# A change to a kernel

A Trainium2 kernel in raw Bass. Each change is traced through the code before it is run; then its result is given, and at the end why.

## The inputs

The reference program's inputs, by name, type and shape:

~~~text
x: float32 [6250, 256]
src: int32 [106250]
dst: int32 [106250]
edge_attr_16: float32 [106250, 16]
edge_attr_4: float32 [106250, 4]
edge_attr_64: float32 [106250, 64]
L0_gnn_W_up0: float32 [64, 64]
L0_gnn_W_up1: float32 [64, 64]
L0_gnn_M1: float32 [16, 64]
L0_gnn_M2: float32 [64, 64]
L0_gnn_M3: float32 [64, 64]
L0_gnn_M4: float32 [64, 256]
L0_gnn_W_lin0: float32 [64, 64]
L0_gnn_W_lin1: float32 [64, 64]
L0_gnn_Wsc0: float32 [64, 64]
L0_gnn_Wsc1: float32 [64, 64]
L0_gnn_Wc0: float32 [64, 5]
L0_gnn_Wc1: float32 [64, 4]
L0_gnn_WB0: float32 [64, 64]
L0_gnn_WB1: float32 [64, 64]
L0_gnn_gamma0: float32 [64]
L0_gnn_beta0: float32 [64]
L0_gnn_gamma1: float32 [64]
L1_gnn_W_src: float32 [256, 256]
L1_gnn_gamma: float32 [256]
L1_gnn_beta: float32 [256]
L2_gnn_W: float32 [256, 256]
L2_gnn_W_e: float32 [64, 256]
L2_gnn_att_src: float32 [8, 32]
L2_gnn_att_dst: float32 [8, 32]
L2_gnn_att_edge: float32 [8, 32]
L2_gnn_bias: float32 [256]
L2_gnn_gamma: float32 [256]
L2_gnn_beta: float32 [256]
L3_gnn_W: float32 [256, 256]
L3_gnn_att_src: float32 [8, 32]
L3_gnn_att_dst: float32 [8, 32]
L3_gnn_bias: float32 [256]
L3_gnn_gamma: float32 [256]
L3_gnn_beta: float32 [256]
~~~

## The kernel

This version passes the check below. Parts that the changes do not touch are left out, as marked.

~~~python
from contextlib import ExitStack
import numpy as np
import concourse.bass as bass
from concourse import mybir
F32 = mybir.dt.float32
BF16 = mybir.dt.bfloat16
I32 = mybir.dt.int32
ALU = mybir.AluOpType
ACT = mybir.ActivationFunctionType
AX = mybir.AxisListType
DVE = mybir.EngineType.DVE
PE = mybir.EngineType.PE
ds = bass.ds
P = 128
N, E, D = 6250, 106250, 256
NT = 49
# ... lines 17 to 21 left out
ST = ET + NT
Z = 7
SP_ = Z * P
C = 64
H, CH = 8, 32
HW = CH + 1
TW = H * HW
G = 7
NG = NT // G
FAR = 1.0e6
PAD = 1 << 20
LOW = -1.0e38
EPS = 1e-5
U = 16
NB = ST // U
U2 = 8
# ... lines 38 to 44 stand in the diff
HD = 2 * HQ * (U + 1) + P + 1
KP = U + 16
class Count:
    def __init__(self, sem):
        self.sem, self.base, self.n = sem, 0, 0
    def inc(self, ins, by=1):
        ins.then_inc(self.sem, by)
        self.n += by
        return ins
    def value(self):
        return self.base + self.n
    def set(self, base):
        self.base, self.n = base, 0
def scope(nc, sems, gathers=()):
    es = ExitStack()
    got = {s: es.enter_context(nc.semaphore(s)) for s in sems}
# ... lines 61 to 107 left out
def later(i):
    return not isinstance(i, int) or i > 0
def known(eng, value):
    return value if isinstance(value, int) else eng.lower_val(value)
def reach(eng, sem, value):
    if not isinstance(value, int) or value > 0:
# ... lines 114 to 116 left out
def tiles(ap):
    return ap.rearrange("(t p) f -> p t f", p=P)
def wide(t):
    return t.rearrange("p a d -> p (a d)")
class Projection:
    names = ["w", "fold", "st", "ag", "ep", "sq", "rc", "h", "tr", "ht", "mm", "o", "st0", "st1", "kp", "sum", "sc"]
    def __init__(self, nc, k, tag, s, es, outputs, width, split=False, att=None, self_score=False):
        self.nc, self.k, self.outputs, self.split, self.att, self.self_score = nc, k, outputs, split, att, self_score
        self.S = {n: s[tag + n] for n in self.names}
# ... lines 126 to 151 left out
    def moments(self, v, t):
        nc, S, b = self.nc, self.S, t % 2
        for g in range(G):
            ins = nc.vector.bn_stats(self.raw[:, g, :], self.k.x[:, t * G + g, :])
        ins.then_inc(S["st"], 1)
        v.wait_ge(S["st"], t + 1)
# ... lines 158 to 166 left out
        nc, S, k, at = self.nc, self.S, self.k, slice(t * G, (t + 1) * G)
# ... lines 168 to 172 left out
    def work(self, a, n):
        nc, S, k = self.nc, self.S, self.k
# ... lines 175 to 177 left out
        sc, sh = k.rstd[:, n:n + 1], k.shift[:, n:n + 1]
        if self.split:
            nc.scalar.activation(hv[:, 0:C], xv[:, 0:C], ACT.Relu, bias=sh, scale=sc)
            nc.scalar.activation(hv[:, C:D].rearrange("p (x c) -> p x c", x=3),
                                 xv[:, C:D].rearrange("p (c x) -> p x c", x=3), ACT.Relu, bias=sh, scale=sc
                                 ).then_inc(S["h"], 1)
        else:
            nc.scalar.activation(hv, xv, ACT.Relu, bias=sh, scale=sc).then_inc(S["h"], 1)
# ... lines 186 to 195 left out
        to, of = self.hT[:, n % 2, :, :].rearrange("p q c -> p (q c)"), self.psT[:, n % 2, 0:2 * P]
# ... lines 197 to 213 left out
        nc, S, t = self.nc, self.S, n // G
# ... lines 215 to 227 left out
    def store(self, eng, t):
        eng.wait_ge(self.S["o"], (t + 1) * G)
        for table, off, wd in self.outputs:
            eng.dma_start(tiles(table[t * G * P:(t + 1) * G * P, :]), self.o[:, t % 2, :, off:off + wd]
# ... lines 232 to 236 left out
        nc, S, w = self.nc, self.S, self.w
# ... lines 238 to 253 left out
                                   ).then_inc(self.S["kp"], 1)
    def scores(self, v):
        nc, k, c, rest = self.nc, self.k, Count(self.S["sc"]), self.rest
        def step(ins):
            c.inc(ins)
            v.wait_ge(c.sem, c.value())
        v.wait_ge(self.S["kp"], NG)
        a_dst = self.kept[:, :, 0:H]
        step(nc.vector.tensor_copy(k.recv[:, :, 0:H], a_dst))
        step(nc.vector.tensor_tensor(rest[:, 0], a_dst, k.recv[:, :, 0:H], ALU.subtract))
        step(nc.vector.tensor_copy(k.recv[:, :, H:2 * H], rest[:, 0]))
        step(nc.vector.tensor_tensor(rest[:, 1], rest[:, 0], k.recv[:, :, H:2 * H], ALU.subtract))
        step(nc.vector.tensor_copy(k.recv[:, :, 2 * H:3 * H], rest[:, 1]))
        if self.self_score:
            step(nc.vector.tensor_tensor(rest[:, 0], a_dst, self.kept[:, :, H:2 * H], ALU.add))
            step(nc.vector.scalar_tensor_tensor(out=k.own[:, :, :], in0=rest[:, 0], scalar=0.2, in1=rest[:, 0],
# ... lines 270 to 276 stand in the diff
    with es:
        S = {n: s["prep_" + n] for n in names + soft}
        def sb(name, shape, dt=F32):
            return es.enter_context(nc.sbuf_tensor("prep_" + name, shape, dt))
        dstn = sb("dstn", [83, 10, P], I32)
        lastf = sb("lastf", [83, 10])
        zero = sb("zero", [1, P])
        pad = sb("pad", [1, P], I32)
        neg = sb("neg", [1, 1], I32)
        thri = sb("thri", [P, NT], I32)
        thr = sb("thr", [P, NT])
        onei = sb("onei", [P, NT], I32)
        ones1 = sb("ones1", [P, NT])
        svi = sb("svi", [P, Z], I32)
        sv = sb("sv", [P, Z])
        ioti = sb("ioti", [P, P], I32)
# ... lines 293 to 312 left out
        run = sb("run", [P, 2, Z, P])
# ... lines 314 to 323 left out
        ct = sb("ct", [NB, 1])
        heads = sb("heads", [NB, HD])
        usew = sb("usew", [NB, P])
        whole = sb("whole", [P, Z], I32)
# ... lines 328 to 335 left out
        def _(sp):
# ... lines 337 to 339 left out
            for off in (0, 2):
                if off:
                    sp.wait_ge(S["pa"], 32)
                for lo, hi in ((1, 817), (817, FT)):
                    e0 = lo * P - 1 + off
                    sp.dma_start(k.dst_tab[lo:hi, off:off + P], k.dst[e0:e0 + (hi - lo) * P].rearrange("(t p) -> t p", p=P)
                                 ).then_inc(S["pd" if off else "pa"], 16)
# ... lines 347 to 355 left out
            for t_, ap in zip(tail, (k.rbf, k.sh)):
                sp.dma_start(t_[:, :], ap[FT * P:E, :].rearrange("e f -> (e f)").partition_broadcast(P)).then_inc(S["tl"], 16)
            sp.wait_ge(S["sc"], 2)
            sp.dma_start(k.dst_rows.rearrange("(m q) p -> q m p", q=P), relb[:, :, :]).then_inc(S["st"], 16)
# ... lines 360 to 362 left out
            sp.dma_start(row[:, :], k.meta[0:1]).then_inc(S["ml"], 16)
            sp.dma_start(nextp[:, 0:Z - 1], k.meta[1, 1:1 + (Z - 1) * P].rearrange("(m q) -> q m", q=P),
                         allow_slow_non_contiguous=True).then_inc(S["nx"], 16)
            sp.dma_start(nextp[0:P - 1, Z - 1:Z], k.meta[1, (Z - 1) * P + 1:SP_].rearrange("(m q) -> q m", q=P - 1),
                         allow_slow_non_contiguous=True).then_inc(S["nx"], 16)
            for a in range(3):
                sp.dma_start(by[:, a, :], k.meta[1 + a, 0:ST].rearrange("(b u) -> b u", u=U)).then_inc(S["hd"], 16)
            sp.dma_start(lastp[1:NB, :], k.meta[2, 0:ST].rearrange("(b u) -> b u", u=U)[0:NB - 1, U - 1:U],
                         allow_slow_non_contiguous=True).then_inc(S["hd"], 16)
            sp.wait_ge(S["sl"], 6)
            sp.dma_start(k.lines.rearrange("(m q) f -> q m f", q=P), lines[:, :, :]).then_inc(S["st"], 16)
# ... lines 374 to 376 left out
            for a in (3, 4):
                sp.dma_start(by[:, a, :], k.meta[1 + a, 0:ST].rearrange("(b u) -> b u", u=U)).then_inc(S["hd"], 16)
            sp.wait_ge(S["cv"], 4)
            sp.dma_start(k.heads, heads[:, :]).then_inc(S["st"], 16)
            sp.wait_ge(S["st"], 16 * 3)
            pj.stored(sp)
        @block.gpsimd
        def _(g):
# ... lines 385 to 405 left out
            for m in range(Z):
                at = bass.IndirectOffsetOnAxis(ap=ti[:, m:m + 1], axis=0)
                g.indirect_dma_start(dsti[:, m, :], None, k.dst_tab, at).then_inc(S["gd"], 16)
            for m in range(Z):
                at = bass.IndirectOffsetOnAxis(ap=ti[:, m:m + 1], axis=0)
                g.indirect_dma_start(srci[:, m, :], None, k.src_tab, at).then_inc(S["gr"], 16)
            def put(m):
                b = m % 3
                g.wait_ge(S[f"g{b}"], 32 * (m // 3 + 1))
                if m == Z - 1:
                    g.wait_ge(S["fx"], 2)
                g.dma_start(k.rbf_steps[m * P:(m + 1) * P, :], extra[b][:, :]).then_inc(S[f"e{b}"], 16)
                g.dma_start(k.sh_steps[m * P:(m + 1) * P, :], extrs[b][:, :]).then_inc(S[f"e{b}"], 16)
            for m in range(Z):
                b = m % 3
                at = bass.IndirectOffsetOnAxis(ap=whole[:, m:m + 1], axis=0)
                if m >= 3:
                    g.wait_ge(S[f"e{b}"], 32 * (m // 3))
                if m >= 2:
                    g.wait_ge(pj.S["o"], (m - 1) * G)
                for to, ap in ((extra, k.rbf), (extrs, k.sh)):
                    g.indirect_dma_start(to[b][:, :], None, ap[0:FT * P, :].rearrange("(t p) f -> t (p f)", p=P), at
                                         ).then_inc(S[f"g{b}"], 16)
                if m >= 1:
                    put(m - 1)
            put(Z - 1)
            for b in range(3):
# ... lines 433 to 439 stand in the diff
            pj.load(a, load_weights)
            pj.root(a, 0)
            pj.root(a, 1)
            for n in range(NT + 2):
                if n < NT:
                    pj.work(a, n)
                if n >= 2:
                    pj.evacuate(a, n - 2)
                    if (n - 2) % G == G - 1:
                        pj.store(a, (n - 2) // G)
                if n % G == 3 and 2 <= n // G + 1 < NG:
                    pj.root(a, n // G + 1)
        @block.tensor
        def _(pe):
            def turned():
                pe.wait_ge(S["gs"], 1)
                for m in range(Z):
                    nc.tensor.transpose(ps[m // 4][:, m % 4 * P:(m % 4 + 1) * P], srcf[:, m, :], k.ident[:, :])
                pe.wait_ge(S["sc"], 1)
                for m in range(Z):
                    nc.tensor.transpose(ps[2 + m // 4][:, m % 4 * P:(m % 4 + 1) * P], rel[:, m, :], k.ident[:, :])
                pe.wait_ge(S["mt"], 1)
                nc.tensor.transpose(ps[1][0:4 * Z, 3 * P:4 * P], meta[:, :, :].rearrange("p a m -> p (a m)"),
                                    k.ident[:, :]).then_inc(S["tr"], 1)
            def turned2():
                pe.wait_ge(S["mt"], 2)
                nc.tensor.transpose(ps[0][0:2 * Z, 0:P], meta2[:, :, :].rearrange("p a m -> p (a m)"), k.ident[:, :]
                                    ).then_inc(S["tr"], 1)
            def turned3():
                pe.wait_ge(S["ct"], 2)
                nc.tensor.transpose(ps[2][0:1, 0:NB], ct[:, :], k.ident[0:NB, 0:NB])
                nc.tensor.transpose(ps[2][:, 64:64 + NB], usew[:, :], k.ident[0:NB, 0:NB]).then_inc(S["tr"], 1)
            pe.wait_ge(S["pool"], 10)
# ... lines 473 to 485 stand in the diff
                    turned3()
        @block.vector
        def _(v):
            c = Count(S["v"])
            def step(ins):
                c.inc(ins)
                v.wait_ge(c.sem, c.value())
            def each(t, n, m):
                return t.unsqueeze(n).broadcast_to(m)
            def project(n0, n1):
                for n in range(n0, n1):
# ... lines 497 to 503 stand in the diff
            v.wait_ge(S["pool"], 9)
            c.inc(nc.vector.tensor_copy(thr[:, :], thri[:, :]))
            c.inc(nc.vector.tensor_copy(ones1[:, :], onei[:, :]))
            c.inc(nc.vector.tensor_copy(sv[:, :], svi[:, :]))
            c.inc(nc.vector.tensor_copy(k.iota[:, :], ioti[:, :]))
            c.inc(nc.vector.tensor_copy(k.lane[:, :], pi[:, :]))
            v.wait_ge(S["ld"], 32)
            step(nc.vector.tensor_copy(lastf[:, :], dstn[:, :, P - 1]))
            step(nc.vector.tensor_tensor(cmp[:, :, :], each(lastf[:, :], 1, [83, NT, 10]),
                                         each(thr[0:83, :], 2, [83, NT, 10]), ALU.is_lt))
            nc.vector.tensor_reduce(cnt[:, :], cmp[:, :, :], AX.X, ALU.add).then_inc(S["cnt"], 1)
            v.wait_ge(S["c"], 1)
            step(nc.vector.tensor_tensor(pos[:, :], ps[0][:, 0:NT], ones1[:, :], ALU.add))
            step(nc.vector.tensor_tensor(big[:, :, :], each(sv[:, :], 2, [P, Z, NT]), each(pos[:, :], 1, [P, Z, NT]),
                                         ALU.is_gt))
            step(nc.vector.tensor_reduce(xs[:, :], big[:, :, :], AX.X, ALU.add))
            step(nc.vector.tensor_tensor(big[:, :, :], each(sv[:, :], 2, [P, Z, NT]), each(pos[:, :], 1, [P, Z, NT]),
                                         ALU.is_equal))
            step(nc.vector.tensor_reduce(ise[:, :], big[:, :, :], AX.X, ALU.add))
            step(nc.vector.tensor_tensor(tf[:, :], sv[:, :], xs[:, :], ALU.subtract))
            step(nc.vector.tensor_tensor(tf[:, :], tf[:, :], ise[:, :], ALU.subtract))
            nc.vector.tensor_scalar(whole[:, :], tf[:, :], float(FT - 1), None, ALU.min)
# ... lines 526 to 535 stand in the diff
                                         each(thr[:, 1:NT], 1, [P, Z, NT - 1]), ALU.is_ge))
            step(nc.vector.tensor_reduce(jm[:, :], big[:, :, 1:NT], AX.X, ALU.add))
            step(nc.vector.scalar_tensor_tensor(out=use[:, :], in0=xs[:, :], scalar=float(P), in1=dstf[:, :, 1],
                                                op0=ALU.mult, op1=ALU.is_le))
            step(nc.vector.tensor_tensor(use[:, :], use[:, :], ise[:, :], ALU.mult))
            step(nc.vector.tensor_tensor(base[:, :], xs[:, :], jm[:, :], ALU.subtract))
            step(nc.vector.tensor_tensor(base[:, :], base[:, :], ise[:, :], ALU.mult))
            step(nc.vector.tensor_tensor(jm[:, :], base[:, :], jm[:, :], ALU.add))
            step(nc.vector.tensor_scalar(base[:, :], jm[:, :], float(P), None, ALU.mult))
            step(nc.vector.scalar_tensor_tensor(out=base[:, :], in0=use[:, :], scalar=FAR, in1=base[:, :],
                                                op0=ALU.mult, op1=ALU.add))
            nc.vector.tensor_tensor(rel[:, :, :], dstf[:, :, 1:P + 1], each(base[:, :], 2, [P, Z, P]), ALU.subtract
                                    ).then_inc(S["sc"], 1)
            v.wait_ge(S["sc"], 1)
            nc.vector.tensor_copy(relb[:, :, :], rel[:, :, :]).then_inc(S["sc"], 1)
            v.wait_ge(S["gr"], 16 * Z)
            nc.vector.tensor_copy(srcf[:, :, :], srci[:, :, :]).then_inc(S["gs"], 1)
            step(nc.vector.tensor_tensor(npen[:, :, 0:P], dstf[:, :, 1:P + 1], dstf[:, :, 0:P], ALU.not_equal))
            step(nc.vector.tensor_scalar(base[:, :], use[:, :], LOW, -LOW, ALU.mult, ALU.add))
            step(nc.vector.tensor_tensor(npen[:, :, 0:P], npen[:, :, 0:P], each(base[:, :], 2, [P, Z, P]), ALU.mult))
            c.inc(nc.vector.tensor_copy(meta[:, 0, :], jm[:, :]))
            c.inc(nc.vector.tensor_scalar(meta[:, 1, :], npen[:, :, 0], -1.0, None, ALU.mult))
            c.inc(nc.vector.tensor_copy(meta[:, 2, :], dstf[:, :, P]))
            step(nc.vector.tensor_scalar(meta[:, 3, :], use[:, :], LOW, None, ALU.mult))
            v.sem_inc(S["mt"], 1)
            v.wait_ge(S["tr"], 1)
            nc.vector.tensor_copy(metaT[:, :], ps[1][0:4 * Z, 3 * P:4 * P]).then_inc(S["me"], 1)
            c.inc(nc.vector.tensor_copy(k.src_of[:, 0:4 * P], ps[0][:, 0:4 * P]))
# ... lines 564 to 570 stand in the diff
            step(nc.vector.tensor_scalar(npen[:, :, P], nextp[:, :], -1.0, None, ALU.mult))
            for m in range(Z):
                c.inc(nc.vector.tensor_tensor_scan(run[:, 0, m, :], none[:, :], npen[:, m, 0:P], 0.0, ALU.add, ALU.max))
                c.inc(nc.vector.tensor_tensor_scan(run[:, 1, m, :][:, ::-1], none[:, :], npen[:, m, 1:P + 1][:, ::-1], 0.0,
                                                   ALU.add, ALU.max))
                project(SECOND + m, SECOND + m + 1)
            v.wait_ge(c.sem, c.value())
            nc.vector.tensor_scalar(lines[:, :, 0:P + 1], npen[:, :, :], -1.0, None, ALU.mult).then_inc(S["sl"], 1)
            project(SECOND + Z, SECOND + Z + 1)
            for a in range(2):
                nc.vector.tensor_scalar(lines[:, :, P + 1 + a * P:P + 1 + (a + 1) * P], run[:, a, :, :], -1.0, None,
                                        ALU.mult).then_inc(S["sl"], 1)
                project(SECOND + Z + 1 + a, SECOND + Z + 2 + a)
            nc.vector.tensor_scalar(meta2[:, 0, :], run[:, 0, :, P - 1], -1.0, None, ALU.mult).then_inc(S["sl"], 1)
            nc.vector.tensor_scalar(meta2[:, 1, :], run[:, 1, :, 0], -1.0, None, ALU.mult).then_inc(S["sl"], 1)
            nc.vector.tensor_tensor(lines[:, :, 3 * P + 1:LW], dstf[:, :, 1:P + 1], dstf[:, :, 2:P + 2], ALU.not_equal
                                    ).then_inc(S["sl"], 1)
            project(SECOND + Z + 3, SECOND + Z + 4)
            v.wait_ge(S["sl"], 6)
# ... lines 590 to 592 left out
            project(FOURTH, THIRD)
            K = U + 1
            nc.vector.memset(heads[:, 0:2 * HQ * K], LOW).then_inc(S["ct"], 1)
            v.wait_ge(S["hd"], 16 * 6)
            v.wait_ge(S["ct"], 1)
            for a in range(2):
                rows_ = heads[:, a * HQ * K:(a + 1) * HQ * K].rearrange("b (h u) -> b h u", u=K)
                nc.vector.tensor_copy(rows_[:, :, 1 - a:K - a], each(by[:, 3 + a, :], 1, [NB, HQ, U])).then_inc(S["cv"], 1)
            step(nc.vector.tensor_tensor(big2[:, 1:NT], lastp[:, :].broadcast_to([NB, NT - 1]), thr[0:NB, 1:NT], ALU.is_ge))
            step(nc.vector.tensor_reduce(ct[:, :], big2[:, 1:NT], AX.X, ALU.add))
            step(nc.vector.scalar_tensor_tensor(out=lastp[:, :], in0=ct[:, :], scalar=-float(P), in1=lastp[:, :],
                                                op0=ALU.mult, op1=ALU.add))
            nc.vector.tensor_scalar(heads[:, 2 * HQ * K:2 * HQ * K + P], k.iota[0:NB, :], lastp[:, 0:1], None,
                                    ALU.is_equal).then_inc(S["cv"], 1)
            nc.vector.tensor_scalar(heads[:, HD - 1:HD], by[:, 0, 0:1], -1.0, None, ALU.is_ge).then_inc(S["cv"], 1)
            step(nc.vector.tensor_copy(usew[:, :].rearrange("b (h u) -> b h u", u=U), each(by[:, 2, :], 1, [NB, H, U])))
            v.sem_inc(S["ct"], 1)
            v.wait_ge(S["tr"], 3)
            nt = k.node_of[:, :].rearrange("o (b u) -> o b u", u=KP)
            c.inc(nc.vector.tensor_copy(nt[:, :, 0:U], row[:, 0:ST].rearrange("o (b u) -> o b u", u=U)))
# ... lines 613 to 619 stand in the diff
                last = to[(Z - 1) % 3][:, 0:n]
# ... lines 621 to 626 stand in the diff
        pj = Projection(nc, k, tag, s, es, outputs, width, att=att, self_score=self_score)
        S = pj.S
        block = es.enter_context(nc.Block())
        @block.sync
        def _(sp):
            pj.load(sp, load_weights)
            for t in range(NG):
                pj.store(sp, t)
            pj.stored(sp)
        @block.scalar
        def _(a):
            pj.root(a, 0)
            for n in range(NT + 2):
                if n < NT:
                    pj.work(a, n)
                if n >= 2:
# ... lines 643 to 674 left out
def aggregate(nc, k, tag, w_e, att_edge):
# ... lines 676 to 678 left out
    with es:
        S = {n: s[tag + n] for n in names + ["gat0", "gat1", "gat2", "gat3"]}
# ... lines 681 to 685 left out
        Q = U2 // 2
        HALF = W // 2
        NF = (ET + EU - 1) // EU
        idx = [sb(f"idx{b}", [P, U2], I32) for b in range(4)]
        rows = [sb(f"rows{b}", [P, U2, W]) for b in range(4)]
        sel = [sb(f"sel{b}", [P, U2, P]) for b in range(4)]
# ... lines 692 to 703 left out
        i_sem, r_sem = [S[f"idx{b}"] for b in range(4)], [S[f"gat{b}"] for b in range(4)]
        per = 16 * U2
        AGE = 4
        def eras(eng, body):
            for t in range(AGE):
                body(t, t, 0, True)
            with eng.Fori(1, (NF - 1) // AGE) as i:
                for c in range(AGE):
                    body(i * AGE + c, c, i, True)
            for t in range((NF - 1) // AGE * AGE, NB2):
                body(t, t % AGE, t // AGE, t < NF)
        def turns(c, i):
            return i * (AGE // 4) + c // 4
        @block.sync
        def _(sp):
            for o in (0, 1):
                sp.dma_start(we[o * C:(o + 1) * C, :], w_e).then_inc(S["w"], 16)
            sp.dma_start(av[:, :], att_edge.rearrange("h c -> (h c)").partition_broadcast(P)).then_inc(S["w"], 16)
            def load(t, c, i, left):
                b, n = c % 4, turns(c, i)
                if later(n):
                    sp.wait_ge(r_sem[b], n * per)
                sp.dma_start(idx[b][:, :], k.src_of[:, ds(t * U2, U2)]).then_inc(i_sem[b], 16)
                if left and later(n):
                    sp.wait_ge(S["ha"], t - 3)
                if left and not (isinstance(t, int) and t == NF - 1):
                    sp.dma_start(f[b][:, :, :], tiles(k.attr[ds(t * (EU * P), EU * P), :])).then_inc(f_sem[b], 16)
                elif left:
                    whole = FT - t * EU
                    sp.dma_start(f[b][:, 0:whole, :], tiles(k.attr[t * EU * P:FT * P, :])).then_inc(f_sem[b], 16)
                    sp.dma_start(f[b][0:LE, whole, :], k.attr[FT * P:E, :]).then_inc(f_sem[b], 16)
            eras(sp, load)
        @block.gpsimd
# ... lines 737 to 750 stand in the diff
        def _(pe):
            def turn(t, b, n):
                pe.wait_ge(f_sem[b], n * 16 + (32 if isinstance(t, int) and t == NF - 1 else 16))
                reach(pe, S["fe"], t)
                for j in range(EU // 2):
                    nc.tensor.transpose(psF[:, j * P:(j + 1) * P],
                                        f[b][:, 2 * j:2 * j + 2, :].rearrange("p u f -> p (u f)"), k.ident[:, :])
            def attribute(t, b):
                pe.wait_ge(S["fe"], t + 1)
                reach(pe, S["ev"], t)
                return nc.tensor.matmul(psS[:, :], V[:, :], fT[:, b, :], start=True, stop=True)
            def sums(t, b, half):
                reach(pe, S["acc"], t * U2 + Q * (half - 1))
                to = psA[:, half]
                for n in range(Q):
# ... lines 766 to 773 left out
            def multiply(t, c, i, left):
# ... lines 775 to 781 left out
                if not isinstance(t, int) or 1 <= t <= NF:
# ... lines 783 to 788 left out
        def _(a):
# ... lines 790 to 793 left out
            def result(t, b, n):
                a.wait_ge(S["hb"], t + 2)
                if later(n):
# ... lines 797 to 800 left out
                a.dma_start(k.edge_tab[ds(t * EU, EU), :].rearrange("(n r) (h e) -> (r h) n e", r=2, h=H),
                            res[:, b, :, :]).then_inc(e_sem[b], 16)
            def one_hot(t, b):
                reach(a, S["hb"], t - 3)
                for u in range(U2):
                    ins = nc.scalar.activation(sel[b][:, u, :], k.iota[:, :], ACT.Abs, bias=k.dst_in[:, ds(t * U2 + u, 1)],
# ... lines 807 to 811 left out
            def body(t, c, i, left):
                if left:
                    leave(t, c % 4, turns(c, i))
                if not (isinstance(t, int) and t >= NB2 - 2):
                    one_hot(t + 2, (c + 2) % 4)
                if not isinstance(t, int) or 1 <= t <= NF:
# ... lines 818 to 824 left out
        def _(v):
# ... lines 826 to 838 left out
            def add(t, c, i, left):
                _, at = nc.values_load_multi_w_load_instructions(
                    k.node_tile[0:1, ds(t * U2, U2)], engines=[DVE], min_val=0, max_val=NT - 1,
                    skip_runtime_bounds_check_because="made in prepare() from counts of at most NT - 1")
                for half in range(2):
                    v.wait_ge(S["hb" if half else "ha"], t + 1)
                    of = psA[:, half]
                    for n in range(Q):
                        u = half * Q + n
                        ready = known(v, t * U2 + u)
                        to = wide(k.acc[:, ds(at[u], 1), :])
# ... lines 850 to 854 left out
                        if u == 0 and isinstance(t, int) and t == 0:
# ... lines 856 to 863 left out
def convolve(nc, k, tag):
# ... lines 865 to 868 left out
    QB = UC // 2
    EC = QB * P
    with es:
        S = {n: s[tag + n] for n in names + gats}
# ... lines 873 to 876 left out
        idx = [sb(f"idx{b}", [P, UC], I32) for b in range(2)]
        rbf = [sb(f"rbf{b}", [P, UC, 16]) for b in range(2)]
        sh = [sb(f"sh{b}", [P, UC, 4]) for b in range(2)]
        rows = [sb(f"rows{b}", [P, 2, 4, D]) for b in range(2)]
        sel = [sb(f"sel{b}", [P, UC, P]) for b in range(2)]
# ... lines 882 to 896 left out
        i_sem = [S["idx0"], S["idx1"]]
        g_sem = [[S["gat00"], S["gat01"]], [S["gat10"], S["gat11"]]]
        lr_sem, ls_sem = [S["lr0"], S["lr1"]], [S["ls0"], S["ls1"]]
        def batches(eng, body):
            for t in range(2):
                body(t, t % 2, t // 2)
            with eng.Fori(1, NBC // 2 - 3) as i:
                for b in range(2):
                    body(i * 2 + b, b, i)
            for t in range(NBC - 6, NBC):
                body(t, t % 2, t // 2)
        def is_one(t):
            return not isinstance(t, int) or t < NBC
        def place(n):
            return n % 2 * 2 + n // 2
        def rbf_load(eng, t, b):
            eng.dma_start(rbf[b][:, :, :], k.rbf_steps[ds(t * UC, UC), :].rearrange("t (e f) -> e t f", f=16)
                          ).then_inc(lr_sem[b], 16)
        @block.sync
        def _(sp):
            for b in range(2):
                sp.dma_start(idx[b][:, :], k.src_of[:, b * UC:(b + 1) * UC]).then_inc(i_sem[b], 16)
                rbf_load(sp, b, b)
            sp.wait_ge(S["wf"], 3)
            for n in range(UC):
                sp.dma_start(m1[n * 16:(n + 1) * 16, n // 2, n % 2 * C:(n % 2 + 1) * C], k.w["M1"]).then_inc(S["w"], 16)
            def load(t, b, i):
                if later(i):
                    for m in range(2):
                        sp.wait_ge(g_sem[b][m], i * 64)
                    sp.dma_start(idx[b][:, :], k.src_of[:, ds(t * UC, UC)]).then_inc(i_sem[b], 16)
                if later(i):
                    sp.wait_ge(S["sk"], (t - 1) * 2)
                sp.dma_start(sh[b][:, :, :], k.sh_steps[ds(t * UC, UC), :].rearrange("t (e f) -> e t f", f=4)
                             ).then_inc(ls_sem[b], 16)
            pairs(sp, NBC, load)
        @block.gpsimd
        def _(g):
# ... lines 935 to 941 stand in the diff
                        g.wait_ge(S["tp"], t * 2 + (m - 1))
# ... lines 943 to 949 stand in the diff
        def _(a):
            def stage(q, t, b):
                n, free = (("rt", "m1"), ("m1", "m2"), ("m2", "m3"), ("m3", None))[q]
                a.wait_ge(S[n], t + 1)
                if free is not None:
                    reach(a, S[free], t - 1)
                else:
                    reach(a, S["tp"], (t - 1) * 2)
                to = (rT, r1, r2, r3)[q][b]
                nc.scalar.activation(to[:, :], psM[:, b, 0:P] if q == 0 else psM[:, b, :],
                                     ACT.Copy if q == 0 else ACT.Silu).then_inc(S[("rx", "a1", "a2", "a3")[q]], 1)
            def spread(t, b, i, m):
                if m == 0:
                    a.wait_ge(ls_sem[b], i * 16 + 16)
                a.wait_ge(g_sem[b][m], i * 64 + 64)
# ... lines 965 to 984 left out
            for t in range(2):
                stage(0, t, t)
                rbf_load(a, t + 2, t)
# ... lines 988 to 991 left out
            rbf_load(a, 4, 0)
# ... lines 993 to 995 left out
            def body(t, b, i):
# ... lines 997 to 999 left out
                if is_one(t + 3):
                    stage(0, t + 3, 1 - b)
                    if is_one(t + 5):
                        rbf_load(a, t + 5, 1 - b)
# ... lines 1004 to 1014 left out
        def _(pe):
            pe.wait_ge(S["w"], 16 * (UC + 6))
# ... lines 1017 to 1043 left out
            def multiply(t, b, m):
                pe.wait_ge(S["msg"], t * 2 + (m + 1))
                pe.wait_ge(S["sel"], t + 1)
                for q in range(2):
                    reach(pe, S["acc"], t * UC + (4 * m + 2 * q - 2))
# ... lines 1049 to 1086 left out
        def _(v):
            nc.vector.memset(k.acc[:, :, 0:D], 0.0).then_inc(S["cl"], 1)
            v.wait_ge(S["w"], 16 * (UC + 6))
            inv3 = float(1.0 / np.sqrt(np.float32(3.0)))
            nc.vector.tensor_scalar(m4[:, 3 * C:], m4[:, 3 * C:], inv3, None, ALU.mult).then_inc(S["wf"], 1)
            def select(t, b, i):
                reach(v, S["mm"], (t - 1) * 4)
                nc.vector.tensor_tensor(sel[b][:, :, :], k.iota[:, :].unsqueeze(1).broadcast_to([P, UC, P]),
                                        k.dst_in[:, ds(t * UC, UC)].unsqueeze(2).broadcast_to([P, UC, P]),
# ... lines 1096 to 1119 left out
            def tiles_of(at, n):
                return nc.values_load_multi_w_load_instructions(
                    k.node_tile[0:1, ds(at, n)], engines=[DVE], min_val=0, max_val=NT - 1,
                    skip_runtime_bounds_check_because="made in prepare() from counts of at most NT - 1")[1]
            def add(t, m, at):
                for q in range(2):
                    v.wait_ge(S["mm"], t * 4 + (2 * m + q + 1))
                    for u in range(2):
                        ready = known(v, t * UC + (4 * m + 2 * q + u))
                        to = wide(k.acc[:, ds(at[2 * q + u], 1), 0:D])
                        ins = nc.vector.tensor_tensor(to, to, psA[:, q, u, :], ALU.add)
                        if isinstance(t, int) and t + m + q + u == 0:
# ... lines 1132 to 1136 left out
            def body(t, b, i):
                first = isinstance(t, int) and t == 0
                products(t, b, i, 0)
                at = [None] * 4 + list(tiles_of(0, 4)) if first else list(tiles_of(t * UC - 4, UC))
                if not first:
# ... lines 1142 to 1149 left out
def contract(nc, k, tag):
    names = ["w", "skip0", "skip1", "tr", "at", "lin", "a", "sq", "c", "b", "out", "o", "vs", "pt", "pq"]
    es, s = scope(nc, [tag + n for n in names])
    with es:
        S = {n: s[tag + n] for n in names}
# ... lines 1155 to 1187 left out
        def _(sp):
# ... lines 1189 to 1192 left out
            for g in range(NQ):
                reach(sp, S["o"], 2 * (g - 1))
                n = min(8, NT - 8 * g)
                sp.dma_start(skip[g % 2][:, 0:n, :], tiles(k.skip[8 * g * P:(8 * g + n) * P, :])
# ... lines 1197 to 1347 left out
def batch_norm(nc, k, tag, gammas, betas, vectors, ptag, load_weights, outputs, att=None):
# ... lines 1349 to 1352 left out
    with es:
        S = {n: s[tag + n] for n in names}
# ... lines 1355 to 1401 left out
        else:
            @block.gpsimd
            def _(g):
                for m in range(Z):
                    b = m % 2
                    reach(g, S[f"e{b}"], 16 * (m // 2))
                    g.indirect_dma_start(score[b][:, :], None, k.edge_tab,
                                         bass.IndirectOffsetOnAxis(ap=k.tile_of[:, m:m + 1], axis=0)
# ... lines 1410 to 1441 left out
        def _(pe):
            def total(t, b, i, more):
                pe.wait_ge(S["y"], t + 1)
                first = t == 0
                for g in range(G):
                    n = LN if t * G + g == NT - 1 else P
                    ins = nc.tensor.matmul(ps[:, 0, 0:D], k.ones[0:n, :], row(t * G + g)[0:n, :], start=first and g == 0,
# ... lines 1449 to 1459 left out
            def total2(t, b, i, more):
                pe.wait_ge(S["sq"], t + 1)
                first = t == 0
                for g in range(G):
                    n = LN if t * G + g == NT - 1 else P
                    ins = nc.tensor.matmul(ps[:, 1, 0:wd], k.ones[0:n, :], sq[0:n, b, g, 0:wd], start=first and g == 0,
# ... lines 1466 to 1553 left out
def gat(nc, k, tag, edge, own):
# ... lines 1555 to 1558 left out
    with es:
        S = {n: s[tag + n] for n in names + ["ga0", "ga1", "ga2"]}
        RW = TW + (H if own else 0)
        K = U + 1
        HU = H * U
# ... lines 1564 to 1569 left out
        idx = [sb(f"idx{b}", [P, U], I32) for b in range(3)]
# ... lines 1571 to 1574 left out
        hd = [sb(f"hd{b}", [P, HD]) for b in range(3)]
# ... lines 1576 to 1580 left out
        sc = sb("sc", [HU, P])
# ... lines 1582 to 1588 left out
        of = sb("of", [P, HQ, K])
# ... lines 1590 to 1602 left out
        ix, lns, hds, aes, gas = ([S[n + str(b)] for b in range(3)] for n in ("ix", "ln", "hd", "ae", "ga"))
        quarter = [(S["q0"], 1), (S["q1"], 1), (S["q2"], 1), (S["dt"], 2)]
        scores, turned, others, factor = slice(3 * P, 4 * P), slice(0, P), slice(P, 2 * P), slice(3 * P, 3 * P + H)
# ... lines 1606 to 1612 left out
        def _(sp):
            def indices(t, b, i):
                if later(i):
                    sp.wait_ge(gas[b], i * full)
                sp.dma_start(idx[b][:, :], k.src_of[:, ds(t * U, U)]).then_inc(ix[b], 16)
            def load(t, b, i):
                if not (isinstance(t, int) and t == NB - 1):
                    indices(t + 1, (b + 1) % 3, i + (b + 1) // 3)
                reach(sp, S["oh"], t)
                sp.dma_start(bc[:, :], k.dst_rows[ds(t * U, U)].rearrange("t e -> (t e)").partition_broadcast(P)
                             ).then_inc(S["bc"], 16)
                if later(i):
                    sp.wait_ge(S["d"], t - 2)
                sp.dma_start(ln[b][:, 0:LU], k.lines[ds(t * U, U), 0:LU].unsqueeze(0).broadcast_to([H, U, LU])
                             ).then_inc(lns[b], 16)
                if edge:
                    sp.dma_start(ae[b][:, :], k.edge_steps[ds(t * U, U), :].rearrange("u (h e) -> h u e", h=H)
                                 ).then_inc(aes[b], 16)
                if later(i):
                    sp.wait_ge(S["dt"], t - 2)
                sp.dma_start(hd[b][:, :], k.heads[ds(t, 1), :].broadcast_to([P, HD])).then_inc(hds[b], 16)
            indices(0, 0, 0)
            triples(sp, NB, load)
# ... lines 1636 to 1649 stand in the diff
        def _(pe):
            def tiles_of(t):
                return nc.values_load_multi_w_load_instructions(
                    k.node_of[0:1, ds(t * KP, U)], engines=[PE], min_val=0, max_val=NT - 1,
                    skip_runtime_bounds_check_because="made in prepare() from counts of at most NT - 1")[1]
            def spread(t, at):
                pe.wait_ge(S["oh"], t + 1)
                reach(pe, S["z"], t)
                for u in range(U):
                    ins = nc.tensor.matmul(psE[:, u * 3 * H:(u + 1) * 3 * H], oneT[:, u * P:(u + 1) * P],
                                           wide(k.recv[:, ds(at[u], 1), :]), start=True, stop=True)
                ins.then_inc(S["sp"], 1)
            def sums(t, b, q):
                half = q // 2
                if q % 2 == 0:
# ... lines 1665 to 1682 left out
            def factors(t, b, i):
# ... lines 1684 to 1686 left out
                nc.tensor.matmul(psT[:, factor], hd[b][:, 2 * HQ * K:2 * HQ * K + P],
                                 ratio[:, :, :].rearrange("p q h -> p (q h)"), start=True, stop=True)
            def back(t):
# ... lines 1690 to 1693 left out
                nc.tensor.transpose(psT[:, turned], df[:, :], k.ident[:, :]).then_inc(S["dt"], 1)
            def body(t, b, i):
                before = (b - 1) % 3
                first = isinstance(t, int) and t == 0
                last_one = isinstance(t, int) and t == NB - 1
                if not last_one:
                    at = tiles_of(t + 1)
                if first:
# ... lines 1702 to 1718 left out
        def _(a):
            def one_hot(t, half):
                u0 = half * (U // 2)
                if not (isinstance(t, int) and t == 0):
                    summed(a, t - 1, half * 2 + 1)
                for u in range(u0, u0 + U // 2):
                    ins = nc.scalar.activation(sel[:, u, :], k.iota[:, :], ACT.Abs, bias=k.dst_in[:, ds(t * U + u, 1)],
# ... lines 1726 to 1730 left out
            def body(t, b, i):
                if not (isinstance(t, int) and t == 0):
# ... lines 1733 to 1741 left out
                nc.scalar.activation(by, psT[:, turned].rearrange("p (h u) -> p h u", h=H), ACT.Exp)
                nc.scalar.activation(psT[:, turned], psT[:, turned], ACT.Exp).then_inc(S["w"], 1)
# ... lines 1744 to 1747 left out
        def _(v):
# ... lines 1749 to 1771 left out
            def within(t, b, i):
                v.wait_ge(S["zt"], t + 1)
                v.wait_ge(lns[b], i * 16 + 16)
                useless = k.mask[:, ds(t, 1)]
# ... lines 1776 to 1782 left out
                nc.vector.scalar_tensor_tensor(out=sc[:, :], in0=zz[:, :], scalar=0.2, in1=zz[:, :], op0=ALU.mult,
                                               op1=ALU.max).then_inc(S["v"], 1)
                v.wait_ge(S["v"], t * 13 + 4)
                nc.vector.tensor_tensor_scan(fwd[:, :], ln[b][:, pen], sc[:, :], LOW, ALU.add, ALU.max
# ... lines 1787 to 1790 left out
            def between(t, b, i):
# ... lines 1792 to 1799 left out
                nc.vector.tensor_tensor_scan(line(ob)[:, ::-1], hd[b][:, HQ * K:2 * HQ * K][:, ::-1], line(tb)[:, ::-1],
                                             LOW, ALU.add, ALU.max).then_inc(S["v"], 1)
                nc.vector.tensor_tensor_scan(line(of), hd[b][:, 0:HQ * K], line(tf), LOW, ALU.add, ALU.max
# ... lines 1803 to 1810 left out
                nc.vector.tensor_scalar(arg[:, :], arg[:, :], 0.0, hd[b][:, HD - 1:HD], ALU.min, ALU.mult
# ... lines 1812 to 1817 left out
            def differ(t, b, i):
# ... lines 1819 to 1828 left out
                nc.vector.tensor_tensor(df[:, :], sc[:, :], mx[:, :], ALU.subtract).then_inc(S["d"], 1)
            def weigh(t, b, i):
                v.wait_ge(S["w"], t + 1)
                weight = psT[:, turned].rearrange("p (h u) -> p u h", h=H)
# ... lines 1833 to 1838 left out
            def add(t, at, q):
                summed(v, t, q)
                of = psA[:, q % 2]
                for n in range(Q):
                    u = q * Q + n
                    ready = known(v, t * U + u if u else t + 1)
                    to = wide(k.acc[:, ds(at[u], 1), :])
# ... lines 1846 to 1855 left out
            def rescale(t, at):
                v.wait_ge(S["w"], t + 1)
                v.wait_ge(S["acc"], t * U)
                to = wide(k.acc[:, ds(at[U], 1), 0:TW]).rearrange("p (h c) -> p h c", c=HW)
                nc.vector.scalar_tensor_tensor(out=to, in0=psT[:, factor].unsqueeze(2).broadcast_to([P, H, HW]),
                                               scalar=1.0, in1=to, op0=ALU.add, op1=ALU.mult).then_inc(S["rs"], 1)
            def tiles_of(t):
                return nc.values_load_multi_w_load_instructions(
                    k.node_of[0:1, ds(t * KP, K)], engines=[DVE], min_val=0, max_val=NT - 1,
                    skip_runtime_bounds_check_because="made in prepare() from counts of at most NT - 1")[1]
            def body(t, b, i):
                first = isinstance(t, int) and t == 0
                last_one = isinstance(t, int) and t == NB - 1
                after, more = (b + 1) % 3, i + (b + 1) // 3
                if first:
# ... lines 1871 to 1877 left out
                if not first:
                    add(t - 1, at, 0)
                between(t, b, i)
                if not first:
# ... lines 1882 to 1884 left out
                if first:
# ... lines 1886 to 1898 left out
def attend(nc, k, tag, bias, gamma, beta, own, out=None):
    names = ["row", "ld0", "ld1", "h", "d", "ex", "t", "y", "sa", "ag", "ep", "sq", "sh", "n", "u", "x", "s0", "s1", "ag2", "gm"]
    es, s = scope(nc, [tag + n for n in names])
    with es:
        S = {n: s[tag + n] for n in names}
# ... lines 1904 to 1938 left out
        def _(sp):
# ... lines 1940 to 1943 left out
            for t in range(NG):
                if own:
                    reach(sp, S["h"], t - 1)
                    sp.dma_start(mine[:, t % 2], tiles(k.sender_rows[t * G * P:(t + 1) * G * P, :])
                                 ).then_inc(S[f"ld{t % 2}"], 16)
            if out is not None:
                for t in range(NG):
                    sp.wait_ge(S["x"], t + 1)
                    n = min((t + 1) * G, NT - 1)
                    sp.dma_start(tiles(out[t * G * P:n * P, :]), k.x[:, t * G:n, :]).then_inc(S[f"s{t % 2}"], 16)
# ... lines 1954 to 1997 left out
        def _(v):
# ... lines 1999 to 2050 left out
            def finish(t):
                v.wait_ge(S["n"], t + 1)
                yt, xt = y[:, t % 2], k.x[:, group(t), :]
# ... lines 2054 to 2056 left out
                nc.vector.tensor_tensor(xt, xt, each(beta_row), ALU.add).then_inc(S["u"], 1)
                v.wait_ge(S["u"], t + 1)
                v.wait_ge(S["gm"], t + 1)
                nc.vector.tensor_tensor(xt, xt, yt, ALU.add).then_inc(S["x"], 1)
# ... lines 2061 to 2071 left out
def build(nc, ins, out):
    k = Net()
    k.x_in, k.src, k.dst = ins["x"], ins["src"], ins["dst"]
# ... lines 2075 to 2092 left out
    with ExitStack() as es:
# ... lines 2094 to 2097 left out
        k.src_of = sb("src_of", [P, SP_], I32)
# ... lines 2099 to 2139 left out
        for layer in (2, 3):
            g = {n[7:]: a for n, a in ins.items() if n.startswith(f"L{layer}_")}
            last = layer == 3
            if last:
                project(nc, k, "p3", by_heads("L3_gnn_W"), 2, [(k.sender_rows, 0, TW)], None,
# ... lines 2145 to 2160 left out
~~~

## The check

Each version is built for the chip and then run in the instruction-level simulator with its race detector on. The run must end, and the outputs must be finite and agree with the reference within bounds. A version can fail by a data race, a semaphore race, a deadlock, NaN or inf, wrong values, a read of memory that it has not written, or a refusal by the build. The simulator fills memory that was never written with NaN and refuses most reads of bytes that still belong to an earlier tile.

## Change 1, to the kernel above

~~~diff
--- before.py
+++ after.py
@@ -38,7 +38,7 @@
 NB2 = ST // U2
 UC = 8
 NBC = ST // UC
-SECOND, FOURTH, THIRD = 21, 32, 40
+EARLY, SECOND, FOURTH, THIRD, BLEND = 7, 21, 32, 40, 46
 EU = 8
 LW = 4 * P + 1
 HQ = H // 4
@@ -270,7 +270,7 @@
                                                 op0=ALU.mult, op1=ALU.max))
 def prepare(nc, k, load_weights):
     names = ["ld", "pd", "fill", "pool", "lf", "cnt", "c", "tile", "step", "gx", "gs", "f", "tr", "ev", "mt", "me", "ms",
-             "ml", "nx", "pn", "sc", "sl", "st", "hd", "v", "ct", "cv", "pa", "xl", "xt", "tl", "fx"]
+             "ml", "nx", "pn", "sc", "sl", "st", "hd", "v", "ct", "cv", "pa", "xt", "tl", "fx"] + [f"x{t}" for t in range(NG)]
     soft = ["gd", "gr"] + [n + str(b) for n in "ge" for b in range(3)]
     es, s = scope(nc, ["prep_" + n for n in names] + ["p0" + n for n in Projection.names],
                   [("prep_" + n, k.gathered.pop()) for n in soft])
@@ -433,7 +433,9 @@
                 g.wait_ge(S[f"e{b}"], 32 * ((Z + 2 - b) // 3))
         @block.scalar
         def _(a):
-            a.dma_start(k.x[:, 0:NT - 1, :], tiles(k.x_in[0:(NT - 1) * P, :])).then_inc(S["xl"], 16)
+            for t in range(NG):
+                lo, hi = t * G, min((t + 1) * G, NT - 1)
+                a.dma_start(k.x[:, lo:hi, :], tiles(k.x_in[lo * P:hi * P, :])).then_inc(S[f"x{t}"], 16)
             a.wait_ge(S["fill"], 5)
             a.wait_ge(pj.S["fold"], 1)
             a.dma_start(k.x[0:LN, NT - 1, :], k.x_in[(NT - 1) * P:N, :]).then_inc(S["xt"], 16)
@@ -473,13 +475,14 @@
             pe.wait_ge(S["fill"], 5)
             pe.wait_ge(S["cnt"], 1)
             nc.tensor.matmul(ps[0][:, 0:NT], k.ones[0:83, :], cnt[:, :], start=True, stop=True).then_inc(S["c"], 1)
-            turned()
             pe.wait_ge(pj.S["w"], 16 * 8)
             for n in range(NT + 1):
                 if n < NT:
                     pj.turn(pe, n)
                 if n >= 1:
                     pj.multiply(pe, n - 1)
+                if n == EARLY:
+                    turned()
                 if n == FOURTH:
                     turned2()
                 if n == THIRD:
@@ -497,7 +500,9 @@
                     pj.copy(v, n)
                     t = n // G
                     if n % G == G - 1 and t + 2 < NG:
-                        v.wait_ge(S["xt"], 16)
+                        v.wait_ge(S[f"x{t + 2}"], 16)
+                        if t + 2 == NG - 1:
+                            v.wait_ge(S["xt"], 16)
                         pj.moments(v, t + 2)
                     if n % G == 3 and 2 <= t + 1 < NG:
                         pj.norm(v, t + 1)
@@ -526,10 +531,11 @@
             nc.vector.tensor_scalar(ti[:, :], tf[:, :], float(ET - 1), None, ALU.min).then_inc(S["tile"], 1)
             nc.vector.tensor_scalar(tailed[:, 0:1], tf[:, Z - 1:Z], float(FT), None, ALU.is_ge)
             step(nc.vector.tensor_scalar(tailed[:, 1:2], tf[:, Z - 1:Z], float(FT), None, ALU.is_lt))
-            v.wait_ge(S["xl"], 16)
             for t in range(2):
+                v.wait_ge(S[f"x{t}"], 16)
                 pj.moments(v, t)
                 pj.norm(v, t)
+            project(0, EARLY)
             v.wait_ge(S["gd"], 16 * Z)
             step(nc.vector.tensor_copy(dstf[:, :, :], dsti[:, :, :]))
             step(nc.vector.tensor_tensor(big[:, :, 1:NT], dstf[:, :, 1:2].broadcast_to([P, Z, NT - 1]),
@@ -564,7 +570,7 @@
             c.inc(nc.vector.tensor_copy(k.src_of[:, 4 * P:Z * P], ps[1][:, 0:3 * P]))
             c.inc(nc.vector.tensor_copy(k.dst_in[:, 0:4 * P], ps[2][:, 0:4 * P]))
             c.inc(nc.vector.tensor_copy(k.dst_in[:, 4 * P:Z * P], ps[3][:, 0:3 * P]))
-            project(0, SECOND)
+            project(EARLY, SECOND)
             v.wait_ge(S["ml"], 16)
             c.inc(nc.vector.tensor_copy(k.node_tile[:, :], row[:, :]))
             v.wait_ge(S["nx"], 32)
@@ -613,7 +619,7 @@
             c.inc(nc.vector.memset(nt[:, NB - 1:NB, U], 0))
             c.inc(nc.vector.tensor_copy(nt[:, 0:NB - 1, U], ps[2][0:1, 1:NB]))
             step(nc.vector.tensor_copy(k.mask[:, :], ps[2][:, 64:64 + NB]))
-            project(THIRD, NT)
+            project(THIRD, BLEND)
             v.wait_ge(S[f"g{(Z - 1) % 3}"], 32 * ((Z - 1) // 3 + 1))
             v.wait_ge(S["tl"], 32)
             for t_, to, n in zip(tail, (extra, extrs), (LE * 16, LE * 4)):
@@ -621,6 +627,7 @@
                 step(nc.vector.tensor_scalar(t_[:, :], t_[:, :], tailed[:, 0:1], None, ALU.mult))
                 nc.vector.scalar_tensor_tensor(out=last, in0=last, scalar=tailed[:, 1:2], in1=t_[:, :], op0=ALU.mult,
                                                op1=ALU.add).then_inc(S["fx"], 1)
+            project(BLEND, NT)
 def project(nc, k, tag, load_weights, weight_loads, outputs, width, att=None, self_score=False):
     es, s = scope(nc, [tag + n for n in Projection.names])
     with es:
@@ -737,14 +744,17 @@
         def _(g):
             def gather(t, c, i, left):
                 b, n = c % 4, turns(c, i)
-                g.wait_ge(i_sem[b], n * 16 + 16)
+                first = isinstance(t, int) and t == 0
+                if not first:
+                    g.wait_ge(i_sem[b], n * 16 + 16)
+                at = k.src_of if first else idx[b]
                 for u in range(U2):
                     if u % Q == 0:
                         if later(n):
                             g.wait_ge(S["hb" if u else "ha"], t - 1)
                         g.sem_inc(S["go"], 1)
                     g.indirect_dma_start(rows[b][:, u, 0:D], None, k.table,
-                                         bass.IndirectOffsetOnAxis(ap=idx[b][:, u:u + 1], axis=0)
+                                         bass.IndirectOffsetOnAxis(ap=at[:, u:u + 1], axis=0)
                                          ).then_inc(r_sem[b], 16)
             eras(g, gather)
         @block.tensor
@@ -935,7 +945,10 @@
             for w in (m1, m2, m3):
                 g.memset(w[:], 0.0).then_inc(S["wf"], 1)
             def gather(t, b, i):
-                g.wait_ge(i_sem[b], i * 16 + 16)
+                first = isinstance(t, int) and t == 0
+                if not first:
+                    g.wait_ge(i_sem[b], i * 16 + 16)
+                at = k.src_of if first else idx[b]
                 for m in range(2):
                     if later(i):
                         g.wait_ge(S["x"], t * 2 + (m - 3))
@@ -943,7 +956,7 @@
                     g.sem_inc(S["go"], 1)
                     for n in range(4):
                         g.indirect_dma_start(rows[b][:, m, place(n), :], None, k.table,
-                                             bass.IndirectOffsetOnAxis(ap=idx[b][:, 4 * m + n:4 * m + n + 1], axis=0)
+                                             bass.IndirectOffsetOnAxis(ap=at[:, 4 * m + n:4 * m + n + 1], axis=0)
                                              ).then_inc(g_sem[b][m], 16)
             pairs(g, NBC, gather)
         @block.scalar
@@ -1636,14 +1649,17 @@
         @block.gpsimd
         def _(g):
             def gather(t, b, i):
-                g.wait_ge(ix[b], i * 16 + 16)
+                first = isinstance(t, int) and t == 0
+                if not first:
+                    g.wait_ge(ix[b], i * 16 + 16)
+                at = k.src_of if first else idx[b]
                 behind = {0: (S["dt"], t - 1), 5: (S["zt"], t), 9: (S["q1"], t - 1), 14: (S["dt"], t)}
                 for u in range(U):
                     if u in behind:
                         reach(g, *behind[u])
                         g.sem_inc(S["go"], 1)
                     g.indirect_dma_start(rows[b][:, u, 0:TW], None, k.sender_rows,
-                                         bass.IndirectOffsetOnAxis(ap=idx[b][:, u:u + 1], axis=0)
+                                         bass.IndirectOffsetOnAxis(ap=at[:, u:u + 1], axis=0)
                                          ).then_inc(gas[b], 16)
             triples(g, NB, gather)
         @block.tensor
~~~

### Trace

1. The hunks, in order.
 - Constants: EARLY=7 and BLEND=46 are added.
 - `prepare` names: `xl` goes, `x0`..`x6` come (semaphores).
 - Scalar: one load of `k.x` becomes seven, each with its own semaphore.
 - PE: `turned()` (banks `ps[0..3]`) moves from before the projection loop to after `multiply(6)`.
 - Vector `project`: waits `x{t+2}`, and `xt` only for group 6.
 - Vector start: waits `x0`, `x1`; `project(0, EARLY)` is placed before the `gd` wait.
 - Vector: `project(EARLY, SECOND)`; `project(THIRD, BLEND)`; `project(BLEND, NT)` after the tail blend.
 - `aggregate`, `convolve`, `gat`: the gather of t=0 reads `k.src_of` and skips its wait on the index semaphore. `idx[0]` is no longer read at t=0.

2. Chunked `k.x`. Chunks are tiles 0-6, 7-13, ..., 35-41, and for t=6 lo=42, hi=min(49,48)=48. They cover 0..47 once. Tile 48 comes from the `xt` load, issued after `a.wait_ge(S["fill"], 5)`. `moments(v, t)` reads `t*G+g`, so group t only: groups 0 and 1 wait `x0`, `x1`; groups 2..6 wait `x{t+2}` at n=6,13,20,27,34. At n=34, t=4, t+2=6=NG-1, so `xt` is waited too. ScalarE reads `k.x` in `work` with `k.rstd` of the group as operand, which follows the vector's moments and norm; the lines of its wait are left out but unchanged. Each semaphore has one DMA of 16, so 16 means landed. This closes.

3. Semaphore count. `prepare` held 32 names, 8 soft and 17 of Projection, 57 in all; it now holds 63. The skill's architecture page gives 256 per core. Any others held at the time are not visible, but six more is small.

4. Does the PE reordering deadlock? Vector, before `turned()` can run, needs `project(0, 7)`: `pj.copy` for n=0..6. These need PE `turn(0..6)`, which now come before `turned()`. At n=7 PE does `turn(7)`, then `multiply(6)`, then `turned()`. `turn(7)` needs `work(7)` of group 1, whose moments and norm ran in `for t in range(2)`. `multiply(6)` needs `copy(6)`, the last one of `project(0, 7)`. At n=6 vector also runs `moments(2)`, waiting only `x2`, whose DMA was issued at the scalar's start. Norm 2 falls at n=10, after EARLY, and ScalarE's root 2 falls at its n=10. PE then waits `gs`, `sc`, `mt`: vector provides them after `gd` and `gr`, which gpsimd issues before its `put` loop. PE's wait for `pj.S["w"]` of 128 is now ahead of `turned()`; ScalarE issues `pj.load` ahead of `root(a, 0)`, which the vector's norm(0) already needs. No cycle.

5. Gpsimd against the new order. At m=2 it waits `pj.S["o"]` 7, which needs `multiply(6)`, before `turned()`. At m=3 it waits 14; PE passes `turned()` without needing the `put` loop. So this closes as well.

6. PSUM reuse. `ps[0][:, 0:NT]` from the `c` matmul is read into `pos` by a `step` long before `gs`, and `turned()` waits `gs`. `turned2` at 32 and `turned3` at 40 still follow `turned()` at 7. The projection uses `psT` and its own banks. Closed.

7. Tail blend. Vector waits `g0` for 32*(6//3+1)=96 after copying n=45. Gpsimd issues the gathers of m=6 after `o` reaches 5*7=35, so evacuate(34), covered by copies to 45. `fx` then releases `put(6)`, and copies 46..48 remain for PE; nothing in the blend needs them. No `moments` or `norm` falls in 46..48 (t+2=8, and n=45 gives t+1=7). Closed.

8. Is `k.src_of` a legal and written index source? It is `[P, SP_]` I32 and `at[:, u:u+1]` is `[P,1]`, like `idx`. It is written by vector copies in `prepare`, an earlier block; the later phases' printed lines only read it. For t=0 the load was `k.src_of[:, 0:U2]`, the same columns. The values agree.

9. What did the removed wait order? In `aggregate`, the sync `load` still runs at t=0: `sp.dma_start(idx[b][:, :], ...).then_inc(i_sem[b], 16)` writes `idx[0]`. The next writer is load t=4 (c=0, n=1): `sp.wait_ge(r_sem[b], n * per)`, 128 of `gat0`, then the DMA into `idx[0]` again. Before, gather 0 waited `i_sem[0]`≥16, so `gat0`=128 implied that the first load had landed. Now gather 0 reads `k.src_of` and depends on nothing of that load. Does anything else order the two writes? The printed readers of `i_sem[0]` are the gathers, and the first to wait is t=4, for 32, after both. The `ha` wait of load t=4 stands after its index DMA. The `f_sem[0]` load follows on the same queue, but sync learns nothing of its completion before that second index DMA; the skill's DMA page says completion is not FIFO per issuing engine and that two DMAs through one queue are not ordered in their writes; the completion semaphore is the ordering. So two writes to `idx[0]` are unordered.

10. Could the detector take one queue as ordered? The passing code has `sp.wait_ge(S["pa"], 32)` between two sync DMAs into overlapping columns of `k.dst_tab`: offsets 0 and 2, with the same values in the overlap (column j holds `dst[lo*P-1+j]` both times). A wait there is needed only if same-queue writes count as unordered. That supports the finding, though it does not prove the detector's rule.

11. The same in `convolve`. `convolve`: sync loads `idx[0]` at the start; load t=2 waits `g_sem[0][m]` for 64, met by gathers that read `k.src_of`, and writes `idx[0]` again. `gat`: `indices(0, 0, 0)`, then `indices(3, 0, 1)` waits `gas[0]` for `full`; by then sync has also passed the `oh` wait of load t=1, raised after the `bc` load, which follows that of `idx[0]` on the same queue and engines. Both lose the same link, but `gat` keeps this other order. Semaphore values: wait 32 on the index semaphore needs both increments in full, so no wrong index is taken by count; a late first load could still overwrite newer indices only if the writes cross.

12. Weighing. The reorderings of `prepare` close, deadlock included. Values are the same in the ordinary timing, since the first load lands long before the gathers of batch 0 end. What remains is the write-after-write on `idx[0]` between the t=0 load and its successor, ordered by nothing printed, present in two phases, `aggregate` and `convolve`. The forecast is a data race, with some doubt over whether the detector counts same-queue DMA writes.

Verdict before the run: it fails with a data race (chance of passing: 27 in 100).

### Result

The version failed with a data race.

~~~text
RaceCondition: Single-core race (core 0)
WRITE(c0idx0) without proper synchronization with prior op WRITE(c0idx0) that updates c0idx0 to 16, but this WRITE only waited on c0idx0 >= 0. Both are SDMA packets (numbered per (queue, engine) ring, over the whole run, in the order their producers registered them): prior is packets on HWDGE queue of SP (qSPDynamicHW) engines 0,1,2,3,4,5,6,7,8,9,10,11,12,13,14,15 (#29 on engine 0); current is packets on HWDGE queue of SP (qSPDynamicHW) engines 0,1,2,3,4,5,6,7,8,9,10,11,12,13,14,15 (#43 on engine 0): same ring (engine 0), but no packet from #29 up to (not including) #43 carries DMB or WB, and  [cut]
Prior Instruction I-1522 :  SP DMACopy out=[dt.int32@c0idx0_set:[[8, 128], [1, 8]]] in=[dt.int32@src_of_set:[[896, 128], [1, 8]]] queue=qSPDynamicHW mode=Copy oob_is_err=True cce_op=AluOpType.bypass single_packet=False ant_dge_precooked=False  update:S[c0idx0]+=16
Current Instruction I-1554 :  SP DMACopy out=[dt.int32@c0idx0_set:[[8, 128], [1, 8]]] in=[dt.int32@src_of_set:R[SP_tmp_1552][[896, 128], [1, 8]]] queue=qSPDynamicHW mode=Copy oob_is_err=True cce_op=AluOpType.bypass single_packet=False ant_dge_precooked=False  update:S[c0idx0]+=16
~~~

## Trying a fix

Step 9 found it, and step 11 the same slip elsewhere. WRITE(c0idx0), I-1522, is an idx[0] load that no gather awaits. I-1554 rewrites it after waiting only for 0. The repair makes each index reload wait for its predecessors, in all three phases.

~~~diff
--- before.py
+++ after.py
@@ -731,4 +731,5 @@
                 if later(n):
                     sp.wait_ge(r_sem[b], n * per)
+                    sp.wait_ge(i_sem[b], n * 16)
                 sp.dma_start(idx[b][:, :], k.src_of[:, ds(t * U2, U2)]).then_inc(i_sem[b], 16)
                 if left and later(n):
@@ -935,4 +936,5 @@
                     for m in range(2):
                         sp.wait_ge(g_sem[b][m], i * 64)
+                    sp.wait_ge(i_sem[b], i * 16)
                     sp.dma_start(idx[b][:, :], k.src_of[:, ds(t * UC, UC)]).then_inc(i_sem[b], 16)
                 if later(i):
@@ -1628,4 +1630,5 @@
                 if later(i):
                     sp.wait_ge(gas[b], i * full)
+                    sp.wait_ge(ix[b], i * 16)
                 sp.dma_start(idx[b][:, :], k.src_of[:, ds(t * U, U)]).then_inc(ix[b], 16)
             def load(t, b, i):
~~~

Before reload n of a buffer, exactly n loads of 16 have been issued on the same engine, so a wait for n * 16 is met without any other engine and orders both the bytes and the increments. It adds no deadlock, semaphore or buffer. The first gathers still skip their wait and read k.src_of. The remaining risk is a fault in a later phase that this race hid. Chance of passing: 86 in 100.

The patched version passed the check.

The run confirms the cause, and the patched version was not run on a chip. The patch cures the fault: only the first reload of `idx[0]` in `aggregate` and `convolve` gains an order, since elsewhere the gathers, or for that reload in `gat` the `oh` wait of step 11, already imply it. It takes back nothing of the change: the first gathers still skip their wait, and the load of `idx[0]` at t=0 is still issued though no gather reads what it brings. "That no gather awaits" is too strong: the gather that follows the reload waits for 32, which counts that load, too late. The message names the buffer of one phase only; the same race in `aggregate` is read from the code, and no run tested the three hunks singly.

## Why change 1 failed

The rule is the message's, and the Trainium skill's page on DMA agrees: writes of two DMAs through one queue are not ordered, and the completion semaphore is what orders them. Before the change gather 0 waited for 16, so its own completion proved that the first load had landed, and the reload's wait for the gathers was enough.

By that page a chip could be harmed too: a late first load could leave batch 0's indices for a later gather. That is unlikely in time and not run.

The trace in hindsight. The forecast was right, for the right cause: step 9 decided it, asking what the removed wait had ordered and following `idx[0]` to its second load, and step 11 carried it to `convolve`. Step 10 inferred the detector's rule from the wait on `pa`; the message settles that doubt, since it names the same ring and still objects. Steps 2 and 4 rest partly on left-out ScalarE and `norm` lines; the reordering in `prepare` stands unchanged in the patched version, which passed the check.

To carry over. When a reader of a buffer is moved to another source and its wait dropped, check whether the buffer's load is still issued and whether the next load into it relied on that wait. Two DMAs on one queue that write the same bytes need the first one's completion proven between them, as by a wait made by the issuing engine itself or by work that it then waits for.
